# A change to a kernel

A Trainium2 kernel in raw Bass. Each change is traced through the code before it is run; then its result is given, and at the end why.

## The inputs

From the reference program:

~~~python
kernel_name = 'mk_xattn_ffn_d2_seqx_r2_e0c076'
~~~

The reference program's inputs, by name, type and shape:

~~~text
x: float32 [8, 512, 512]
ctx_1024: float32 [8, 77, 512]
mask_BxS2_ik0: int32 [8, 77]
L0_xattn_q_w: float32 [512, 512]
L0_xattn_q_b: float32 [512]
L0_xattn_k_w: float32 [512, 512]
L0_xattn_k_b: float32 [512]
L0_xattn_v_w: float32 [512, 512]
L0_xattn_v_b: float32 [512]
L0_ffn_packed_weight: int32 [65536]
L0_ffn_weight_scale: float32 [1]
L0_ffn_bias: float32 [512]
L1_xattn_Wq: float32 [512, 16, 64]
L1_xattn_bq: float32 [16, 64]
L1_xattn_Wk: float32 [512, 16, 64]
L1_xattn_bk: float32 [16, 64]
L1_xattn_Wv: float32 [512, 16, 64]
L1_xattn_bv: float32 [16, 64]
L1_xattn_Wo: float32 [16, 64, 512]
L1_xattn_bo: float32 [512]
L1_ffn_w_freq_real: float32 [512, 512]
L1_ffn_w_freq_imag: float32 [512, 512]
L1_ffn_bias: float32 [512]
~~~

## The kernel

This version passes the check below. Parts that the changes do not touch are left out, as marked.

~~~python
import numpy as np
import concourse.bass as bass
from concourse import mybir
from contextlib import ExitStack
F32 = mybir.dt.float32
F16 = mybir.dt.float16
BF16 = mybir.dt.bfloat16
I32 = mybir.dt.int32
ALU = mybir.AluOpType
ACT = mybir.ActivationFunctionType
AX = mybir.AxisListType
P = 128
B, S, D = 8, 512, 512
KEYS = 77
ROWS = B * KEYS
NT = S // P
ND = D // P
H0, H1 = 32, 64
D1 = 16 * H1
ND1 = D1 // P
# ... lines 21 to 27 left out
MAGIC = 12582912.0
PS = 256.0
BIG = -1e30
class Count:
    def __init__(self):
        self.base, self.local = 0, 0
# ... lines 34 to 64 stand in the diff
PER_HI = {s: sum(u[0] == s for u in HI_ORDER) for s in STAGES}
class Iteration:
    def __init__(self, i, present):
        self.i, self.present = i, present
        lag = {"W": -1, "X": 0, "Y": 1, "Z": 2}
# ... lines 70 to 75 stand in the diff
            if per.get(s):
                out = out + self.done[s] * per[s]
        return out
    def bank(self, *use):
        k = self.order.index(use)
        return k % 2, self.total(PER) + k
    def hi(self, *use):
        return self.total(PER_HI) + self.hi_order.index(use)
    def unit(self, stage, u):
        k = u + (8 if stage == "Y" and "X" in self.present else 0)
        return self.total({"X": 8, "Y": 8}) + k
# ... lines 87 to 101 left out
def program(nc, x, ctxT, mask, wq0, bq0, wk0, bk0, wv0, bv0, packed, wscale, bf0,
# ... lines 103 to 106 left out
    scr_v1 = nc.dram_tensor("scr_v1", (RC * P, 4, 2 * G * H1), F16, kind="Internal").ap()
    keep = ExitStack()
    with keep:
        def sb(stack, name, shape, dt):
            return stack.enter_context(nc.sbuf_tensor(name, shape, dt))
        k = {}
        k["wq0"] = sb(keep, "wq0_hl", [P, 2, ND, D], F16)
        k["wq1"] = sb(keep, "wq1_hl", [P, 2, ND, D1], F16)
# ... lines 115 to 117 left out
        k["ident"] = sb(keep, "ident", [P, P], F32)
        k["identb"] = sb(keep, "identb", [P, P], BF16)
        k["bq0"] = sb(keep, "bq0_s", [P, ND], F32)
        k["bq1"] = sb(keep, "bq1_s", [P, ND1], F32)
        k["bo"] = sb(keep, "bo_b", [P, D], F32)
        k["bf0"] = sb(keep, "bf0_b", [P, D], F32)
        k["bf1"] = sb(keep, "bf1_b", [P, D], F32)
        k["maskall"] = sb(keep, "maskall", [1, B, KEYS], BF16)
        k["scale"] = sb(keep, "scale", [P, 16], F32)
        k["inv"] = sb(keep, "inv", [P, 16], F32)
        k["factor"] = sb(keep, "factor", [P, 8], F32)
# ... lines 129 to 131 left out
S_CTX, S_WK0, S_WV0, S_WK1A, S_WK1B, S_WV1A, S_WV1B, S_K0, S_V0, S_K1, S_V1, S_WF, S_WQ0, S_WQ1, S_WO, S_M = range(16)
F_E0, F_E1, F_PV0, F_OUT, F_WSC, F_A, F_KV = range(7)
# ... lines 134 to 147 left out
    step(dve.tensor_scalar(k["inv"][:, slot:slot + 1], a, 1.0 / 32.0, None, ALU.mult))
def setup_context(nc, k, ctxT, wk0, bk0, wv0, bv0, wk1, bk1, wv1, bv1, scr_k0, scr_k1, scr_v0, scr_v1):
    here = ExitStack()
    with here:
        def sb(name, shape, dt):
            return here.enter_context(nc.sbuf_tensor(name, shape, dt))
        def sem(name):
            return here.enter_context(nc.semaphore(name))
        stage = sb("a_stage", [P, 2, ND, ROWS], F32)
# ... lines 157 to 172 left out
        W = [(S_CTX, ROWS, ctxT), (S_WK0, D, wk0), (S_WV0, D, wv0), (S_WK1A, D, wk1[:, :, 0:D]), (S_WK1B, D, wk1[:, :, D:D1]),
             (S_WV1A, D, wv1[:, :, 0:D]), (S_WV1B, D, wv1[:, :, D:D1])]
# ... lines 175 to 193 left out
        def _(sp):
            for n, (slot, width, src) in enumerate(W):
                if n >= 2:
                    sp.wait_ge(lo_done, nth[n - 2] + 1)
# ... lines 198 to 248 left out
                step(dve.tensor_tensor(k["factor"][:, F_KV:F_KV + 1], k["inv"][:, S_CTX:S_CTX + 1],
                                       k["inv"][:, slot:slot + 1], ALU.mult))
# ... lines 251 to 350 left out
def setup_weights(nc, k, mask, wq0, bq0, packed, wscale, bf0, wq1, bq1, wo, bo, wf, bf1, dft, eye):
    here = ExitStack()
    with here:
# ... lines 354 to 357 left out
        stage = sb("b_stage", [P, 2, 8 * D], F32)
# ... lines 359 to 368 left out
        bank = here.enter_context(nc.psum_tensor("b_bank", [P, 4, D], F32))
# ... lines 370 to 376 left out
        W = [(S_WF, wf_hl, wf, 2 * ND * D), (S_WQ0, k["wq0"], wq0, ND * D), (S_WQ1, k["wq1"], wq1, ND * D1),
             (S_WO, k["wo"], wo, ND1 * D)]
# ... lines 379 to 405 left out
        def _(dve):
# ... lines 407 to 430 left out
            step(dve.tensor_copy(k["identb"][:, :], k["ident"][:, :]))
# ... lines 432 to 451 left out
            step(dve.tensor_scalar(k["factor"][:, F_A:F_A + 1], k["inv"][:, S_WF:S_WF + 1], 4.0 / D, None, ALU.mult))
            for j in range(ND):
                dve.wait_ge(full, 2 * ND + j + 1)
                dve.tensor_scalar(mf[:, j, :], bank[:, j % 4, :], k["factor"][:, F_A:F_A + 1], None, ALU.mult).then_inc(free, 1)
# ... lines 456 to 462 left out
                    step(dve.tensor_scalar(f, k["inv"][:, a:a + 1], c, None, ALU.mult))
                else:
                    step(dve.tensor_scalar(f, k["inv"][:, a:a + 1], k["inv"][:, b:b + 1], None, ALU.mult))
# ... lines 466 to 473 left out
        def _(act):
            def hi_part(n, slot, src, out):
                act.wait_ge(scale_ready, n + 1)
                act.activation(flat(out, 0), src, ACT.Copy, scale=k["scale"][:, slot:slot + 1]).then_inc(hi_done, 1)
            hi_part(0, S_WF, stage[:, 0, :], wf_hl)
            hi_part(1, S_WQ0, stage[:, 1, 0:ND * D], k["wq0"])
            for j in range(2 * ND):
                act.wait_ge(full, j + 1)
                act.activation(a_hl[:, j // ND, 0, j % ND, :], bank[:, j % 4, :], ACT.Copy, scale=0.25).then_inc(a_hi, 1)
# ... lines 483 to 513 left out
def layers(nc, k, x, scr_k0, scr_k1, scr_v0, scr_v1, out):
    here = ExitStack()
    with here:
        def sb(name, shape, dt):
            return here.enter_context(nc.sbuf_tensor(name, shape, dt))
        def sem(name):
            return here.enter_context(nc.semaphore(name))
        x1 = sb("x1", [P, NT, D], F32)
        x2 = sb("x2", [P, NT, D], F32)
        x2b = sb("x2b", [P, NT, D], F32)
        x3 = sb("x3", [P, NT, D], F32)
        xn = sb("xn", [P, NT, D], F32)
        qi = sb("qi", [P, NT, D], BF16)
        xT = sb("xT", [P, 2, ND, S], F16)
        xT4 = sb("xT4", [P, 2, ND, S], F16)
        qiT = sb("qiT", [P, ND, S], BF16)
        q0T = sb("q0T", [P, 2, ND, S], F16)
        qc = sb("qc", [P, 2, ND1, S], F16)
        prT = sb("prT", [CH, 2, G, 3, S], F16)
        pr = [sb(f"pr{i}", [P, 2, GKP], F32) for i in range(4)]
        kd = sb("kd", [P, 2, ND1, KEYS], F16)
# ... lines 535 to 543 left out
        mean, half = sb("mean", [P, 4, NT], F32), sb("half", [P, 4, NT], F32)
        var, rstd = sb("var", [P, 4, NT], F32), sb("rstd", [P, 4, NT], F32)
        mhalf = sb("mhalf", [P, NT], F32)
        amax, ascale, cscale = sb("amax", [P, NT], F32), sb("ascale", [P, NT], F32), sb("cscale", [P, NT], F32)
        sc = here.enter_context(nc.psum_tensor("scores", [P, 2, 2, D], F32))
        ptb = here.enter_context(nc.psum_tensor("ptb", [P, 2, D], F32))
        wb = here.enter_context(nc.psum_tensor("wb", [P, 2, D], F32))
        dve_step, prep = sem("dve_step"), sem("prep")
        x_loaded, k0_loaded, k1_loaded, v0_loaded, v1_loaded, stored = (sem(n) for n in (
            "x_loaded", "k0_loaded", "k1_loaded", "v0_loaded", "v1_loaded", "stored"))
        k0_ready, k1_ready = sem("k0_ready"), sem("k1_ready")
        bank_full, bank_hi, bank_free = sem("bank_full"), sem("bank_hi"), sem("bank_free")
        scores_full, max_ready, exp_done, sums_ready, probs_ready = (sem(n) for n in (
            "scores_full", "max_ready", "exp_done", "sums_ready", "probs_ready"))
        prT_full, prT_hi, prT_free = sem("prT_full"), sem("prT_hi"), sem("prT_free")
        ln_var = [sem(f"ln_var{i}") for i in range(4)]
        ln_rstd = [sem(f"ln_rstd{i}") for i in range(4)]
        ln_done = [sem(f"ln_done{i}") for i in range(4)]
        x1_biased, x2_biased, x3_biased = sem("x1_biased"), sem("x2_biased"), sem("x3_biased")
        x_v = x.rearrange("b (p t) d -> b p t d", t=NT)
        out_v = out.rearrange("b (p t) d -> b p t d", t=NT)
        PIECES = []
        for hh in range(4):
            r = hh * KEYS
            while r < (hh + 1) * KEYS:
                c = r // CH
                n = min((c + 1) * CH, (hh + 1) * KEYS) - r
# ... lines 571 to 583 stand in the diff
                        sp.dma_start(v0b[r0:r0 + n, c, hh - c, :, :, :].rearrange("p h g d -> p (h g d)"), src).then_inc(v0_loaded, 16)
                    else:
                        src = scr_v1[bass.ds(b * KEYS + k0, n), hh, :]
                        sp.dma_start(v1b[r0:r0 + n, :, :, V1SLOT[hh, c], :].rearrange("p h g d -> p (h g) d"),
                                     src.rearrange("p (q d) -> p q d", d=H1)).then_inc(v1_loaded, 16)
            sp.wait_ge(prep, PREP)
            def body(it, loop):
# ... lines 591 to 606 stand in the diff
            walk(sp, body)
            sp.wait_ge(stored, 16 * B)
        @block.gpsimd
        def _(pool):
# ... lines 611 to 620 left out
            def rstd_of(j, b):
                pool.wait_ge(ln_var[j], b + 1)
                pool.tensor_tensor(rstd[:, j, :], var[:, j, :], mhalf[:, :], ALU.pow).then_inc(ln_rstd[j], 1)
            def normalise(U, n):
                p = pr[n % 4]
                pool.wait_ge(sums_ready, U + 1)
# ... lines 627 to 663 stand in the diff
            act.wait_ge(prep, PREP)
            def hi_part(it, use, o, **kw):
                bank, n = it.bank(*use)
                act.wait_ge(bank_full, n + 1)
                src = wb[:, bank, :]
                if len(o.shape) == 3:
                    src = src.rearrange("p (c n) -> p c n", c=ND)
                act.activation(o, src, **kw).then_inc(bank_hi, 1)
            def transposed(it, stage, t, o):
                hi_part(it, (stage, "t", t), o[:, 0, :, t * P:(t + 1) * P], func=ACT.Copy)
            def exp(it, stage, u):
                U = it.unit(stage, u)
                act.wait_ge(max_ready, U + 1)
                f = F_E0 if stage == "X" else F_E1
                for h in range(8):
                    g, col = h // 4, (h % 4) * KEYS
                    ins = act.activation(pr[u % 4][:, g, col:col + KEYS], sc[:, u % 2, g, col:col + KEYS], ACT.Exp,
                                         bias=bias_e[:, u % 4, h:h + 1], scale=k["factor"][:, f:f + 1],
# ... lines 682 to 688 stand in the diff
                               scale=PS).then_inc(prT_hi, 1)
            def diagonal(layer, it, b):
                kd, kb, n, w = (k0d, k0b, 4, H0) if layer == 0 else (k1d, k1b, 2, H1)
                act.wait_ge(k0_loaded if layer == 0 else k1_loaded, (b + 1) * 16)
                for j in range(n):
                    last = act.activation(kb[j * w:(j + 1) * w, :, :, j, :], kd[j * w:(j + 1) * w, :, :, :], ACT.Copy)
                if layer == 0:
                    act.activation(mrow[:, :, :], k["maskall"][:, bass.ds(b, 1), :].broadcast_to([1, 4, KEYS]), ACT.Copy).then_inc(k0_ready, 1)
                else:
                    last.then_inc(k1_ready, 1)
# ... lines 699 to 734 stand in the diff
            step = Chain(dve, dve_step)
            dve.wait_ge(prep, PREP)
            def ln_stats(j, src, tiles):
                for t in tiles:
                    last = dve.bn_stats(stats[:, j, t, :], src[:, t, :])
                if tiles[-1] == NT - 1:
# ... lines 741 to 749 left out
                    dve.tensor_tensor(var[:, j, :], var[:, j, :], half[:, j, :], ALU.add).then_inc(ln_var[j], 1)
            def ln_apply(j, src, tiles, b, signal=True):
                if tiles[0] == 0:
                    dve.wait_ge(ln_rstd[j], b + 1)
                for t in tiles:
                    ins = dve.tensor_scalar(xn[:, t, :], src[:, t, :], mean[:, j, t:t + 1], rstd[:, j, t:t + 1],
# ... lines 756 to 772 stand in the diff
                src = wb[:, bank, :]
                if len(lo.shape) == 3:
                    src = src.rearrange("p (c n) -> p c n", c=ND)
                if isinstance(bias, float):
                    ins = dve.tensor_tensor(lo, src, hi, ALU.subtract)
                else:
                    ins = dve.scalar_tensor_tensor(out=lo, in0=src, scalar=bias, in1=hi, op0=ALU.add, op1=ALU.subtract)
                ins.then_inc(bank_free, 1)
            def add_to(it, use, o, factor, a):
                bank, n = it.bank(*use)
                dve.wait_ge(bank_full, n + 1)
                dve.scalar_tensor_tensor(out=o, in0=wb[:, bank, :], scalar=factor, in1=a,
                                         op0=ALU.mult, op1=ALU.add).then_inc(bank_free, 1)
            def transposed(it, stage, t, o):
                c = slice(t * P, (t + 1) * P)
                lo_part(it, (stage, "t", t), o[:, 1, :, c], o[:, 0, :, c])
            def four(ap):
                return ap.rearrange("p g (h n) -> p g h n", h=4)
            def maxima(it, stage, u):
                U = it.unit(stage, u)
                dve.wait_ge(scores_full, U + 1)
                s = four(sc[:, u % 2, :, 0:GK])
                m = mx[:, u % 4, :].rearrange("p (g h) -> p g h", g=2)
                step(dve.tensor_reduce(m, s, AX.X, ALU.max))
                f = F_E0 if stage == "X" else F_E1
                dve.tensor_scalar(bias_e[:, u % 4, :], mx[:, u % 4, :], k["factor"][:, f:f + 1], -1.0,
                                  ALU.mult, ALU.mult).then_inc(max_ready, 1)
            def sums(it, stage, u):
                U = it.unit(stage, u)
# ... lines 802 to 808 stand in the diff
                    ins = dve.scalar_tensor_tensor(out=pair[1][:, 3 * g:3 * g + 3], in0=ptb[0:CH, g, 0:3 * P].rearrange("p (c n) -> p c n", c=3),
                                                   scalar=PS, in1=pair[0][:, 3 * g:3 * g + 3], op0=ALU.mult, op1=ALU.subtract)
                ins.then_inc(prT_free, 1)
            f = k["factor"]
            def values0_done(it, t):
                add_to(it, ("X", "pv", t), x1[:, t, :], f[:, F_PV0:F_PV0 + 1], x1[:, t, :])
                dve.wait_ge(bank_free, it.bank("X", "pv", t)[1] + 1)
                ln_stats(1, x1, [t])
            def body(it, loop):
                X, Y, Z, Wb = (it.done[s] for s in "XYZW")
                pres = it.present
# ... lines 820 to 910 stand in the diff
            walk(dve, body)
        @block.tensor
        def _(pe):
            pe.wait_ge(prep, PREP)
            ident, identb = k["ident"], k["identb"]
            def take(it, *use):
                bank, n = it.bank(*use)
# ... lines 918 to 935 stand in the diff
                    ins = products(pe, wb[:, bank, :], lambda h: w[:, h, c, m * P:(m + 1) * P], lambda h: src[:, h, c, :],
# ... lines 937 to 943 stand in the diff
                for gg in range(2):
                    g = 2 * half + gg
                    if stage == "X":
                        o = sc[:, u % 2, gg, 0:GK]
                        pe.matmul(o, ones[:, :], mrow[:, :, :].rearrange("o h n -> o (h n)"), start=True, stop=False)
                        ins = products(pe, o, lambda h: q0T[:, h, g, tok],
                                       lambda h: k0b[:, h, g, :, :].rearrange("p j n -> p (j n)"), False, True)
                    else:
                        for e in range(2):
                            pair = 2 * g + e
# ... lines 954 to 956 left out
            def probs_transpose(it, stage, u):
                U = it.unit(stage, u)
                pe.wait_ge(probs_ready, U + 1)
                if not (isinstance(U, int) and U < 1):
                    pe.wait_ge(prT_free, U)
                for gg in range(2):
                    for c in range(3):
                        ins = pe.transpose(ptb[0:CH, gg, c * P:(c + 1) * P], pr[u % 4][:, gg, c * CH:(c + 1) * CH], ident[:, :])
                ins.then_inc(prT_full, 1)
            def values0(it, t):
                bank = take(it, "X", "pv", t)
                pe.wait_ge(prT_free, it.unit("X", 2 * t + 1) + 1)
                first = True
                for g in range(G):
                    for c in range(3):
                        o = wb[:, bank, g * P + c * H0:g * P + (c + 2) * H0]
                        ins = products(pe, o, lambda h: prT[:, h, g, c, t * P:(t + 1) * P], lambda h: v0b[:, c, :, h, g, :],
                                       first, g == G - 1 and c == 2, skip=True)
                        first = False
# ... lines 976 to 983 stand in the diff
                                   lambda h: prT[:, h, g, c, :], n == 0, n == 1)
# ... lines 985 to 1005 stand in the diff
                ins.then_inc(bank_full, 1)
# ... lines 1007 to 1064 stand in the diff
    c, s = np.cos(a), np.sin(a)
    parts = []
    for m in (c, s, -s):
        hi = m.astype(np.float16)
# ... lines 1069 to 1072 left out
def kernel(**inputs):
# ... lines 1074 to 1112 left out
    for name, v in data.items():
        v = np.ascontiguousarray(v)
        arrays[f"in_{name}"] = v
        args.append(nc.dram_tensor(f"in_{name}", v.shape, mybir.dt.from_np(v.dtype), kind="ExternalInput").ap())
# ... lines 1117 to 1120 left out
~~~

## The check

Each version is built for the chip and then run in the instruction-level simulator with its race detector on. The run must end, and the outputs must be finite and agree with the reference within bounds. A version can fail by a data race, a semaphore race, a deadlock, NaN or inf, wrong values, a read of memory that it has not written, or a refusal by the build. The simulator fills memory that was never written with NaN and refuses most reads of bytes that still belong to an earlier tile.

## Change 1, to the kernel above

~~~diff
--- before.py
+++ after.py
@@ -34,31 +34,17 @@
     def next(self):
         self.local += 1
         return self.base + self.local
-BANK_ORDER = []
-for _s in range(10):
-    if _s < NT:
-        BANK_ORDER.append(("Y", "t", _s))
-    if _s % 2 == 1 and _s < 8:
-        BANK_ORDER.append(("Z", "out", _s // 2))
-    if _s in (4, 6, 8):
-        BANK_ORDER.append(("X", "pv", _s // 2 - 2))
-for _m in range(ND1):
-    BANK_ORDER.append(("Y", "q", _m))
-    if _m == 0:
-        BANK_ORDER.append(("X", "pv", NT - 1))
-    if 3 <= _m < 3 + NT:
-        BANK_ORDER.append(("X", "t", _m - 3))
-for _t in range(NT):
-    BANK_ORDER += [("X", "f", _t), ("Z", "t", _t)]
-F1_STEP = {0: 0, 1: 1, 3: 2, 5: 3}
-T1_STEP = {4: (0, 1), 5: (2, 3)}
-for _s in range(10):
-    if _s in F1_STEP:
-        BANK_ORDER.append(("Z", "f", F1_STEP[_s]))
-    BANK_ORDER += [("W", "t", t) for t in T1_STEP.get(_s, ())]
-    if _s >= 6:
-        BANK_ORDER.append(("W", "q", _s - 6))
-BANK_ORDER += [("Y", "pv", j) for j in range(ND1)]
+A_USES = [[("Y", "t", 0), ("Y", "t", 1)], [("Z", "out", 0)], [("Y", "t", 2), ("Y", "t", 3)], [("Z", "out", 1)],
+          [("X", "pv", 0)], [("Z", "out", 2)], [("X", "pv", 1)], [("Z", "out", 3)],
+          [("X", "pv", 2), ("Y", "q", 0)], [("Y", "q", 1)]]
+M_USES = [("X", "pv", 3), ("Y", "q", 2), ("Z", "t", 0), ("Z", "t", 1), ("Y", "q", 3), ("Z", "t", 2), ("Z", "t", 3), ("Y", "q", 4)]
+B_USES = [[("Y", "q", 5)], [("Y", "q", 6), ("X", "t", 0)], [("Y", "q", 7), ("X", "t", 1)],
+          [("X", "t", 2), ("X", "t", 3), ("Z", "f", 0)], [("X", "f", 0), ("X", "f", 1), ("Z", "f", 1)],
+          [("X", "f", 2), ("X", "f", 3), ("Z", "f", 2)], [("Y", "pv", 0), ("Z", "f", 3)], [("Y", "pv", 1), ("Y", "pv", 2)],
+          [("Y", "pv", 3), ("W", "t", 0), ("W", "t", 1), ("W", "t", 2), ("W", "t", 3)], [("W", "q", 0)]]
+C_USES = [("W", "q", 1), ("Y", "pv", 4), ("W", "q", 2), ("Y", "pv", 5), ("W", "q", 3), ("Y", "pv", 6), ("Y", "pv", 7)]
+BANK_ORDER = sum(A_USES, []) + M_USES + sum(B_USES, []) + C_USES
+AFTER_W = len(BANK_ORDER) - 1 - BANK_ORDER.index(("W", "q", 3))
 HI_ORDER = [u for u in BANK_ORDER if u[:2] in (("Y", "t"), ("Y", "q"), ("Z", "t"), ("W", "t"), ("W", "q"), ("Y", "pv"))]
 STAGES = "XYZW"
 PER = {s: sum(u[0] == s for u in BANK_ORDER) for s in STAGES}
@@ -70,6 +56,8 @@
         self.done = {s: (i - lag[s] if s in present else (0 if isinstance(i, int) and i < lag[s] else B)) for s in STAGES}
         self.order = [u for u in BANK_ORDER if u[0] in present]
         self.hi_order = [u for u in HI_ORDER if u[0] in present]
+    def uses(self, listed):
+        return [u for u in listed if u[0] in self.present]
     def total(self, per):
         out = 0
         for s in STAGES:
@@ -571,13 +559,16 @@
                 PIECES.append((hh, c, r - c * CH, r - hh * KEYS, n))
                 r += n
         V1SLOT = {(0, 0): 0, (1, 0): 1, (1, 1): 3, (2, 1): 4, (2, 2): 6, (3, 2): 7}
+        def unit_place(stage, u):
+            return (u // 2, u % 2) if stage == "X" else (u % NT, u // NT)
         PREP = 7
         block = here.enter_context(nc.Block())
         @block.sync
         def _(sp):
-            def load_kv(layer, b):
+            def load_k(layer, b):
                 scr_k, kl, width = (scr_k0, k0_loaded, 2 * ND * KEYS) if layer == 0 else (scr_k1, k1_loaded, 2 * ND1 * KEYS)
                 sp.dma_start(kd[:, :, :, :].rearrange("p h m n -> p (h m n)")[:, 0:width], scr_k[:, b, :]).then_inc(kl, 16)
+            def load_v(layer, b):
                 for hh, c, r0, k0, n in PIECES:
                     if layer == 0:
                         src = scr_v0[bass.ds(b * KEYS + k0, n), hh, :]
@@ -591,16 +582,20 @@
                 i = it.i
                 if "Y" in it.present:
                     sp.wait_ge(k0_ready, it.done["X"] + 1 if "X" in it.present else B)
+                    load_k(1, it.done["Y"])
                     if not (isinstance(i, int) and i == 1):
                         sp.wait_ge(bank_full, it.bank(*it.order[0])[1])
-                    load_kv(1, it.done["Y"])
+                    load_v(1, it.done["Y"])
                 if "W" in it.present:
+                    if "Y" in it.present:
+                        sp.wait_ge(k1_ready, it.done["Y"] + 1)
+                    load_k(0, it.done["W"])
+                    if "X" in it.present:
+                        sp.wait_ge(bank_full, it.bank("X", "pv", NT - 1)[1] + 1)
+                    load_v(0, it.done["W"])
                     if "X" in it.present:
                         sp.wait_ge(bank_free, it.bank("X", "f", NT - 1)[1] + 1)
-                    if "Y" in it.present:
-                        sp.wait_ge(k1_ready, it.done["Y"] + 1)
                     sp.dma_start(x1[:, :, :], x_v[it.done["W"]]).then_inc(x_loaded, 16)
-                    load_kv(0, it.done["W"])
                 if "Z" in it.present:
                     sp.wait_ge(bank_free, it.bank("Z", "f", NT - 1)[1] + 1)
                     sp.dma_start(out_v[it.done["Z"]], x3[:, :, :]).then_inc(stored, 16)
@@ -627,37 +622,36 @@
                 v = p[:, :, 0:GK].rearrange("p g (h n) -> p g h n", h=4)
                 s = sm[:, n % 4, :].rearrange("p (g h u) -> p g h u", g=2, u=1).broadcast_to([P, 2, 4, KEYS])
                 pool.tensor_tensor(v, v, s, ALU.mult).then_inc(probs_ready, 1)
-            def add_bias(o, a, bias, ready, normed, b):
-                for t in range(NT):
-                    if normed is not None:
-                        pool.wait_ge(normed, NT * b + t + 1)
-                    pool.tensor_tensor(o[:, t, :], a[:, t, :], bias[:, :], ALU.add).then_inc(ready, 1)
+            def add_bias(o, a, bias, ready, normed, b, t):
+                if normed is not None:
+                    pool.wait_ge(normed, NT * b + t + 1)
+                pool.tensor_tensor(o[:, t, :], a[:, t, :], bias[:, :], ALU.add).then_inc(ready, 1)
             def body(it, loop):
                 X, Y, Z, Wb = (it.done[s] for s in "XYZW")
-                if "X" in it.present:
+                pres = it.present
+                if "X" in pres:
                     for u in range(8):
                         normalise(it.unit("X", u), u)
-                if "Z" in it.present:
+                if "Z" in pres:
                     rstd_of(3, Z)
-                if "X" in it.present:
-                    rstd_of(1, X)
-                if "Y" in it.present:
-                    if "Z" in it.present:
-                        pool.wait_ge(bank_free, it.bank("Z", "out", NT - 1)[1] + 1)
-                    add_bias(x2b, x2, k["bo"], x2_biased, None, Y)
-                if "X" in it.present:
-                    add_bias(x1, x1, k["bf0"], x1_biased, ln_done[1], X)
-                if "Z" in it.present:
-                    add_bias(x3, x3, k["bf1"], x3_biased, ln_done[3], Z)
-                if "W" in it.present and "Y" not in it.present:
-                    rstd_of(0, Wb)
-                if "Y" in it.present:
-                    for u in range(8):
-                        if u == 1 and "W" in it.present:
-                            rstd_of(0, Wb)
+                for t in range(NT):
+                    if t == 2 and "X" in pres:
+                        rstd_of(1, X)
+                    if "Y" in pres:
+                        if t == 0 and "Z" in pres:
+                            pool.wait_ge(bank_free, it.bank("Z", "out", NT - 1)[1] + 1)
+                        add_bias(x2b, x2, k["bo"], x2_biased, None, Y, t)
+                for u in range(8):
+                    if "Z" in pres and u < NT:
+                        add_bias(x3, x3, k["bf1"], x3_biased, ln_done[3], Z, u)
+                    if u == 6 and "X" in pres:
+                        rstd_of(2, X)
+                    if u == 7 and "W" in pres:
+                        rstd_of(0, Wb)
+                    if "Y" in pres:
                         normalise(it.unit("Y", u), u)
-                if "X" in it.present:
-                    rstd_of(2, X)
+                    if "X" in pres and u < NT:
+                        add_bias(x1, x1, k["bf0"], x1_biased, ln_done[1], X, u)
             walk(pool, body)
         @block.scalar
         def _(act):
@@ -682,7 +676,7 @@
                                          accum_out=sm[:, u % 4, h:h + 1])
                 ins.then_inc(exp_done, 1)
             def prT_high(it, stage, u):
-                U, t, h = it.unit(stage, u), u // 2, u % 2
+                U, (t, h) = it.unit(stage, u), unit_place(stage, u)
                 act.wait_ge(prT_full, U + 1)
                 o = prT[:, 0, 2 * h:2 * h + 2, :, t * P:(t + 1) * P]
                 act.activation(o, ptb[0:CH, :, 0:3 * P].rearrange("p g (c n) -> p g c n", c=3), ACT.Copy,
@@ -699,36 +693,34 @@
             def body(it, loop):
                 X, Y, Z, Wb = (it.done[s] for s in "XYZW")
                 pres = it.present
-                if "Y" in pres:
-                    diagonal(1, it, Y)
+                def high(use):
+                    stage, what, n = use
+                    if what == "t" and stage != "X":
+                        transposed(it, stage, n, xT4 if stage == "Z" else xT)
+                    elif what == "q":
+                        q, bias = (qc, k["bq1"]) if stage == "Y" else (q0T, k["bq0"])
+                        hi_part(it, use, q[:, 0, n, :], func=ACT.Identity, bias=bias[:, n:n + 1])
+                    elif use[:2] == ("Y", "pv"):
+                        hi_part(it, use, qc[:, 0, n, :], func=ACT.Copy)
+                def softmax(stage, listed, s):
+                    if stage in pres and s >= 2:
+                        prT_high(it, stage, s - 2)
+                    if stage in pres and s < 8:
+                        exp(it, stage, s)
+                    for use in it.uses(listed[s]):
+                        high(use)
                 for s in range(10):
-                    if "X" in pres and s < 8:
-                        exp(it, "X", s)
-                    if "Y" in pres and s < NT:
-                        transposed(it, "Y", s, xT)
-                    if "X" in pres and s >= 2:
-                        prT_high(it, "X", s - 2)
-                if "Y" in pres:
-                    for m in range(ND1):
-                        hi_part(it, ("Y", "q", m), qc[:, 0, m, :], func=ACT.Identity, bias=k["bq1"][:, m:m + 1])
-                if "Z" in pres:
-                    for t in range(NT):
-                        transposed(it, "Z", t, xT4)
+                    softmax("X", A_USES, s)
+                    if s == 3 and "Y" in pres:
+                        diagonal(1, it, Y)
+                for use in it.uses(M_USES):
+                    high(use)
                 for s in range(10):
-                    if "Y" in pres and s < 8:
-                        exp(it, "Y", s)
-                    if "W" in pres:
-                        for t in T1_STEP.get(s, ()):
-                            transposed(it, "W", t, xT)
-                        if s >= 6:
-                            hi_part(it, ("W", "q", s - 6), q0T[:, 0, s - 6, :], func=ACT.Identity, bias=k["bq0"][:, s - 6:s - 5])
-                    if "Y" in pres and s >= 2:
-                        prT_high(it, "Y", s - 2)
-                if "W" in pres:
-                    diagonal(0, it, Wb)
-                if "Y" in pres:
-                    for j in range(ND1):
-                        hi_part(it, ("Y", "pv", j), qc[:, 0, j, :], func=ACT.Copy)
+                    softmax("Y", B_USES, s)
+                    if s == 8 and "W" in pres:
+                        diagonal(0, it, Wb)
+                for use in it.uses(C_USES):
+                    high(use)
             walk(act, body)
         @block.vector
         def _(dve):
@@ -756,17 +748,19 @@
                                             ALU.subtract, ALU.mult)
                     if signal:
                         ins.then_inc(ln_done[j], 1)
-                    else:
-                        step(ins)
-            def quantise(t):
-                a, c = amax[:, t:t + 1], cscale[:, t:t + 1]
-                step(dve.tensor_reduce(a, xn[:, t, :], AX.X, ALU.max, apply_absolute_value=True))
-                step(dve.tensor_scalar(a, a, 1e-5, None, ALU.max))
-                step(dve.tensor_scalar(c, a, k["factor"][:, F_WSC:F_WSC + 1], None, ALU.mult))
-                step(dve.reciprocal(ascale[:, t:t + 1], a))
-                step(dve.tensor_scalar(ascale[:, t:t + 1], ascale[:, t:t + 1], 127.0, None, ALU.mult))
-                step(dve.tensor_scalar(xn[:, t, :], xn[:, t, :], ascale[:, t:t + 1], MAGIC, ALU.mult, ALU.add))
-                dve.tensor_scalar(qi[:, t, :], xn[:, t, :], MAGIC, 127.0, ALU.subtract, ALU.min).then_inc(ln_done[1], 1)
+                return ins
+            def quantise(t, b):
+                pair = slice(t, t + 2)
+                step(ln_apply(1, x1, [t, t + 1], b, signal=False))
+                step(dve.tensor_reduce(amax[:, pair], xn[:, pair, :], AX.X, ALU.max, apply_absolute_value=True))
+                step(dve.tensor_scalar(amax[:, pair], amax[:, pair], 1e-5, None, ALU.max))
+                dve.tensor_scalar(cscale[:, pair], amax[:, pair], k["factor"][:, F_WSC:F_WSC + 1], None, ALU.mult)
+                step(dve.reciprocal(ascale[:, pair], amax[:, pair]))
+                step(dve.tensor_scalar(ascale[:, pair], ascale[:, pair], 127.0, None, ALU.mult))
+                for j in (t, t + 1):
+                    ins = dve.tensor_scalar(xn[:, j, :], xn[:, j, :], ascale[:, j:j + 1], MAGIC, ALU.mult, ALU.add)
+                step(ins)
+                dve.tensor_scalar(qi[:, pair, :], xn[:, pair, :], MAGIC, 127.0, ALU.subtract, ALU.min).then_inc(ln_done[1], 2)
             def lo_part(it, use, lo, hi, bias=0.0):
                 bank, n = it.bank(*use)
                 dve.wait_ge(bank_hi, it.hi(*use) + 1)
@@ -802,7 +796,7 @@
                 dve.wait_ge(exp_done, U + 1)
                 dve.reciprocal(sm[:, u % 4, :], sm[:, u % 4, :]).then_inc(sums_ready, 1)
             def prT_low(it, stage, u):
-                U, t, h = it.unit(stage, u), u // 2, u % 2
+                U, (t, h) = it.unit(stage, u), unit_place(stage, u)
                 dve.wait_ge(prT_hi, U + 1)
                 pair = [prT[:, j, 2 * h:2 * h + 2, :, t * P:(t + 1) * P].rearrange("p g c n -> p (g c) n") for j in range(2)]
                 for g in range(2):
@@ -820,91 +814,76 @@
                 if loop:
                     start = step.count.base + step.count.local
                     step.count.base, step.count.local = start + (it.i - loop[0]) * STEPS_PER_ITERATION, 0
+                def low(use):
+                    stage, what, n = use
+                    if use[:2] == ("X", "t"):
+                        bank, before = it.bank(*use)
+                        dve.wait_ge(bank_full, before + 1)
+                        dve.tensor_copy(qiT[:, :, n * P:(n + 1) * P], wb[:, bank, :].bitcast(BF16)[:, 0:D].rearrange(
+                            "p (c n) -> p c n", c=ND)).then_inc(bank_free, 1)
+                    elif what == "t":
+                        transposed(it, stage, n, xT4 if stage == "Z" else xT)
+                    elif what == "q":
+                        q, bias = (qc, k["bq1"]) if stage == "Y" else (q0T, k["bq0"])
+                        lo_part(it, use, q[:, 1, n, :], q[:, 0, n, :], bias[:, n:n + 1])
+                    elif use[:2] == ("X", "pv"):
+                        values0_done(it, n)
+                    elif use[:2] == ("Y", "pv"):
+                        lo_part(it, use, qc[:, 1, n, :], qc[:, 0, n, :])
+                    elif what == "out":
+                        if n == 0 and not (isinstance(Z, int) and Z == 0):
+                            dve.wait_ge(stored, 16 * Z)
+                        dve.wait_ge(x2_biased, NT * Z + n + 1)
+                        add_to(it, use, x3[:, n, :], f[:, F_OUT:F_OUT + 1], x2b[:, n, :])
+                    elif use[:2] == ("X", "f"):
+                        dve.wait_ge(x1_biased, NT * X + n + 1)
+                        if "Y" in pres:
+                            dve.wait_ge(x2_biased, NT * Y + n + 1)
+                        add_to(it, use, x2[:, n, :], cscale[:, n:n + 1], x1[:, n, :])
+                    else:
+                        dve.wait_ge(x3_biased, NT * Z + n + 1)
+                        add_to(it, use, x3[:, n, :], k["inv"][:, S_M:S_M + 1], x3[:, n, :])
+                def softmax(stage, listed, s):
+                    if stage in pres:
+                        if 1 <= s < 9:
+                            sums(it, stage, s - 1)
+                        if s < 8:
+                            maxima(it, stage, s)
+                        if s >= 2:
+                            prT_low(it, stage, s - 2)
+                    for use in it.uses(listed[s]):
+                        low(use)
                 for s in range(10):
-                    if "X" in pres and s < 8:
-                        maxima(it, "X", s)
-                    if "Y" in pres and s < NT:
-                        transposed(it, "Y", s, xT)
-                    if "X" in pres and 1 <= s < 9:
-                        sums(it, "X", s - 1)
-                    if "Z" in pres and s % 2 == 1 and s < 8:
-                        t = s // 2
-                        if t == 0 and not (isinstance(Z, int) and Z == 0):
-                            dve.wait_ge(stored, 16 * Z)
-                        dve.wait_ge(x2_biased, NT * Z + t + 1)
-                        add_to(it, ("Z", "out", t), x3[:, t, :], f[:, F_OUT:F_OUT + 1], x2b[:, t, :])
-                    if "X" in pres:
-                        if s >= 2:
-                            prT_low(it, "X", s - 2)
-                        if s in (4, 6, 8):
-                            values0_done(it, s // 2 - 2)
-                    if "Z" in pres and s >= 8:
-                        if s == 8:
-                            dve.wait_ge(bank_free, it.bank("Z", "out", NT - 1)[1] + 1)
-                        ln_stats(3, x3, [2 * s - 16, 2 * s - 15])
-                for m in range(ND1):
-                    if "Y" in pres:
-                        lo_part(it, ("Y", "q", m), qc[:, 1, m, :], qc[:, 0, m, :], k["bq1"][:, m:m + 1])
-                    if "X" in pres:
-                        if m == 0:
-                            values0_done(it, NT - 1)
-                        if 2 <= m < 2 + NT:
-                            ln_apply(1, x1, [m - 2], X, signal=False)
-                            quantise(m - 2)
-                        if 3 <= m < 3 + NT:
-                            t = m - 3
-                            bank, n = it.bank("X", "t", t)
-                            dve.wait_ge(bank_full, n + 1)
-                            dve.tensor_copy(qiT[:, :, t * P:(t + 1) * P], wb[:, bank, :].bitcast(BF16)[:, 0:D].rearrange(
-                                "p (c n) -> p c n", c=ND)).then_inc(bank_free, 1)
-                    if "Z" in pres and m >= 6:
-                        if m == 6 and "X" in pres:
+                    softmax("X", A_USES, s)
+                    if "Z" in pres and s == 8:
+                        dve.wait_ge(bank_free, it.bank("Z", "out", NT - 1)[1] + 1)
+                        ln_stats(3, x3, list(range(NT)))
+                    if "Z" in pres and s == 9:
+                        ln_apply(3, x3, list(range(NT)), Z)
+                for n, use in enumerate(M_USES):
+                    if use[0] in pres:
+                        low(use)
+                    if "X" in pres and n == 4:
+                        quantise(0, X)
+                for s in range(10):
+                    if "W" in pres and s == 8:
+                        if "X" in pres:
                             dve.wait_ge(ln_done[1], NT * (X + 1))
-                        ln_apply(3, x3, [2 * m - 12, 2 * m - 11], Z)
-                for t in range(NT):
-                    if "X" in pres:
-                        dve.wait_ge(x1_biased, NT * X + t + 1)
-                        if "Y" in pres:
-                            dve.wait_ge(x2_biased, NT * Y + t + 1)
-                        add_to(it, ("X", "f", t), x2[:, t, :], cscale[:, t:t + 1], x1[:, t, :])
-                    if "Z" in pres:
-                        transposed(it, "Z", t, xT4)
-                for s in range(10):
-                    if "Y" in pres and s < 8:
-                        maxima(it, "Y", s)
-                    if "Z" in pres and s in F1_STEP:
-                        t = F1_STEP[s]
-                        dve.wait_ge(x3_biased, NT * Z + t + 1)
-                        add_to(it, ("Z", "f", t), x3[:, t, :], k["inv"][:, S_M:S_M + 1], x3[:, t, :])
-                    if "Y" in pres and 1 <= s < 9:
-                        sums(it, "Y", s - 1)
-                    if "W" in pres:
-                        if s == 1:
-                            dve.wait_ge(x_loaded, 16 * (Wb + 1))
-                        if s in (1, 2):
-                            ln_stats(0, x1, [2 * s - 2, 2 * s - 1])
-                        if s == 3:
-                            if "Z" in pres:
-                                dve.wait_ge(bank_full, it.bank("Z", "t", NT - 1)[1] + 1)
-                            ln_apply(0, x1, list(range(NT)), Wb)
-                        for t in T1_STEP.get(s, ()):
-                            transposed(it, "W", t, xT)
-                        if s >= 6:
-                            lo_part(it, ("W", "q", s - 6), q0T[:, 1, s - 6, :], q0T[:, 0, s - 6, :], k["bq0"][:, s - 6:s - 5])
-                    if "Y" in pres and s >= 2:
-                        prT_low(it, "Y", s - 2)
-                if "X" in pres:
-                    dve.wait_ge(bank_free, it.bank("X", "f", NT - 1)[1] + 1)
-                    if "W" in pres:
-                        dve.wait_ge(bank_full, it.bank("W", "t", NT - 1)[1] + 1)
-                for j in range(ND1):
-                    if "Y" in pres:
-                        lo_part(it, ("Y", "pv", j), qc[:, 1, j, :], qc[:, 0, j, :])
-                    if "X" in pres:
-                        if j < 4:
-                            ln_stats(2, x2, [j])
-                        else:
-                            ln_apply(2, x2, [j - 4], X)
+                        ln_apply(0, x1, list(range(NT)), Wb)
+                    softmax("Y", B_USES, s)
+                    if "X" in pres and s == 0:
+                        quantise(2, X)
+                    if "X" in pres and s == 5:
+                        dve.wait_ge(bank_free, it.bank("X", "f", NT - 1)[1] + 1)
+                        ln_stats(2, x2, list(range(NT)))
+                    if "W" in pres and s == 7:
+                        dve.wait_ge(x_loaded, 16 * (Wb + 1))
+                        ln_stats(0, x1, list(range(NT)))
+                for n, use in enumerate(C_USES):
+                    if use[0] in pres:
+                        low(use)
+                    if "X" in pres and n < NT:
+                        ln_apply(2, x2, [n], X)
                 if loop:
                     assert step.count.local == STEPS_PER_ITERATION, step.count.local
                     step.count.base, step.count.local = start + (loop[1] - loop[0]) * STEPS_PER_ITERATION, 0
@@ -918,18 +897,18 @@
                 if not (isinstance(n, int) and n < 2):
                     pe.wait_ge(bank_free, n - 1)
                 return bank
-            def transpose_tiles(it, stage, j, b, tiles):
-                for t in tiles:
-                    bank = take(it, stage, "t", t)
-                    pe.wait_ge(ln_done[j], NT * b + t + 1)
-                    for c in range(ND):
-                        if stage == "X":
-                            ins = pe.transpose(wb[:, bank, :].bitcast(BF16)[:, c * P:(c + 1) * P], qi[:, t, c * P:(c + 1) * P], identb[:, :])
-                        else:
-                            ins = pe.transpose(wb[:, bank, c * P:(c + 1) * P], xn[:, t, c * P:(c + 1) * P], ident[:, :])
-                    ins.then_inc(bank_full, 1)
-            def project(it, stage, m, w, cols, src, what="q"):
-                bank = take(it, stage, what, m)
+            def transpose_tile(it, stage, t):
+                j = "WXYZ".index(stage)
+                bank = take(it, stage, "t", t)
+                pe.wait_ge(ln_done[j], NT * it.done[stage] + t + 1)
+                for c in range(ND):
+                    if stage == "X":
+                        ins = pe.transpose(wb[:, bank, :].bitcast(BF16)[:, c * P:(c + 1) * P], qi[:, t, c * P:(c + 1) * P], identb[:, :])
+                    else:
+                        ins = pe.transpose(wb[:, bank, c * P:(c + 1) * P], xn[:, t, c * P:(c + 1) * P], ident[:, :])
+                ins.then_inc(bank_full, 1)
+            def project(it, stage, m, w, src):
+                bank = take(it, stage, "q", m)
                 if m == 0:
                     pe.wait_ge(bank_free, it.bank(stage, "t", NT - 1)[1] + 1)
                 for c in range(ND):
@@ -937,7 +916,7 @@
                                    c == 0, c == ND - 1)
                 ins.then_inc(bank_full, 1)
             def scores(it, stage, u):
-                U, t, half = it.unit(stage, u), u // 2, u % 2
+                U, (t, half) = it.unit(stage, u), unit_place(stage, u)
                 if not (isinstance(U, int) and U < 2):
                     pe.wait_ge(exp_done, U - 1)
                 tok = slice(t * P, (t + 1) * P)
@@ -976,8 +955,8 @@
                 ins.then_inc(bank_full, 1)
             def values1(it, pair):
                 bank = take(it, "Y", "pv", pair)
-                if pair == 0:
-                    pe.wait_ge(prT_free, it.unit("Y", 7) + 1)
+                if pair % 4 == 0:
+                    pe.wait_ge(prT_free, it.unit("Y", pair + 3) + 1)
                 g, e = pair // 2, pair % 2
                 for n, (c, slot) in enumerate(((0, 0), (1, 2)) if e == 0 else ((1, 4), (2, 6))):
                     ins = products(pe, wb[:, bank, :], lambda h: v1b[:, h, g, slot:slot + 2, :].rearrange("p s d -> p (s d)"),
@@ -985,21 +964,21 @@
                 ins.then_inc(bank_full, 1)
             def output(it, t):
                 bank = take(it, "Z", "out", t)
+                if t == 0:
+                    pe.wait_ge(bank_free, it.bank(*it.order[0])[1])
                 for j in range(ND1):
                     ins = products(pe, wb[:, bank, :], lambda h: qc[:, h, j, t * P:(t + 1) * P], lambda h: k["wo"][:, h, j, :],
                                    j == 0, j == ND1 - 1)
                 ins.then_inc(bank_full, 1)
             def ffn0(it, t):
                 bank = take(it, "X", "f", t)
-                if t == 0:
-                    pe.wait_ge(bank_free, it.bank("X", "t", NT - 1)[1] + 1)
+                pe.wait_ge(bank_free, it.bank("X", "t", t)[1] + 1)
                 for c in range(ND):
                     ins = pe.matmul(wb[:, bank, :], qiT[:, c, t * P:(t + 1) * P], k["tern"][:, c, :], start=c == 0, stop=c == ND - 1)
                 ins.then_inc(bank_full, 1)
             def ffn1(it, t):
                 bank = take(it, "Z", "f", t)
-                if t == 0:
-                    pe.wait_ge(bank_free, it.bank("Z", "t", NT - 1)[1] + 1)
+                pe.wait_ge(bank_free, it.bank("Z", "t", t)[1] + 1)
                 for c in range(ND):
                     ins = products(pe, wb[:, bank, :], lambda h: xT4[:, h, c, t * P:(t + 1) * P], lambda h: k["m"][:, h, c, :],
                                    c == 0, c == ND - 1)
@@ -1007,58 +986,51 @@
             def body(it, loop):
                 X, Y, Z, Wb = (it.done[s] for s in "XYZW")
                 pres = it.present
+                def fill(use):
+                    stage, what, n = use
+                    if what == "t":
+                        transpose_tile(it, stage, n)
+                    elif what == "q":
+                        project(it, stage, n, *((k["wq1"], xT) if stage == "Y" else (k["wq0"], xT)))
+                    elif what == "out":
+                        output(it, n)
+                    elif what == "pv":
+                        (values0 if stage == "X" else values1)(it, n)
+                    else:
+                        (ffn0 if stage == "X" else ffn1)(it, n)
+                def softmax(stage, listed, s):
+                    if stage in pres:
+                        if s + 1 < 8:
+                            if stage == "Y" and s + 1 == NT:
+                                pe.wait_ge(bank_free, it.bank("Y", "q", ND1 - 1)[1] + 1)
+                            scores(it, stage, s + 1)
+                        if s >= 2:
+                            probs_transpose(it, stage, s - 2)
+                    for use in it.uses(listed[s]):
+                        fill(use)
                 if "X" in pres:
                     pe.wait_ge(k0_ready, X + 1)
-                    pe.wait_ge(v0_loaded, 16 * len(PIECES) * (X + 1))
-                    pe.wait_ge(bank_free, it.bank(*it.order[0])[1])
-                if "Z" in pres and "X" not in pres:
-                    pe.wait_ge(bank_free, it.bank(*it.order[0])[1])
+                    later = 0 if isinstance(it.i, int) and it.i < 2 else AFTER_W
+                    pe.wait_ge(bank_free, it.bank(*it.order[0])[1] - later)
+                    scores(it, "X", 0)
                 for s in range(10):
-                    if "X" in pres and s < 8:
-                        scores(it, "X", s)
-                    if "Y" in pres and s < NT:
-                        transpose_tiles(it, "Y", 2, Y, [s])
-                    if "Z" in pres and s % 2 == 1 and s < 8:
-                        output(it, s // 2)
-                    if "X" in pres:
-                        if s >= 2:
-                            probs_transpose(it, "X", s - 2)
-                        if s in (4, 6, 8):
-                            values0(it, s // 2 - 2)
-                for m in range(ND1):
-                    if "Y" in pres:
-                        project(it, "Y", m, k["wq1"], D1, xT)
-                    if "X" in pres:
-                        if m == 0:
-                            values0(it, NT - 1)
-                        if 3 <= m < 3 + NT:
-                            transpose_tiles(it, "X", 1, X, [m - 3])
-                for t in range(NT):
-                    if "X" in pres:
-                        ffn0(it, t)
-                    if "Z" in pres:
-                        transpose_tiles(it, "Z", 3, Z, [t])
+                    if s == 4 and "X" in pres:
+                        pe.wait_ge(v0_loaded, 16 * len(PIECES) * (X + 1))
+                    softmax("X", A_USES, s)
+                for use in it.uses(M_USES):
+                    fill(use)
                 if "Y" in pres:
                     pe.wait_ge(k1_ready, Y + 1)
-                    pe.wait_ge(v1_loaded, 16 * len(PIECES) * (Y + 1))
+                    pe.wait_ge(bank_free, it.bank("Y", "q", 3)[1] + 1)
+                    scores(it, "Y", 0)
                 for s in range(10):
-                    if "Y" in pres and s < 8:
-                        if s == 0:
-                            pe.wait_ge(bank_free, it.bank("Y", "q", ND1 - 1)[1] + 1)
-                        scores(it, "Y", s)
-                    if "Z" in pres and s in F1_STEP:
-                        ffn1(it, F1_STEP[s])
-                    if "W" in pres:
-                        transpose_tiles(it, "W", 0, Wb, T1_STEP.get(s, ()))
-                        if s >= 6:
-                            project(it, "W", s - 6, k["wq0"], D, xT)
-                    if "Y" in pres and s >= 2:
-                        probs_transpose(it, "Y", s - 2)
-                if "Y" in pres:
-                    for j in range(ND1):
-                        values1(it, j)
+                    if s == 6 and "Y" in pres:
+                        pe.wait_ge(v1_loaded, 16 * len(PIECES) * (Y + 1))
+                    softmax("Y", B_USES, s)
+                for use in it.uses(C_USES):
+                    fill(use)
             walk(pe, body)
-STEPS_PER_ITERATION = 4 * 3 + 2 * 8 + NT * 7
+STEPS_PER_ITERATION = 4 * 3 + 2 * 8 + NT // 2 * 6
 def constants():
     n = np.arange(D)
     a = 2.0 * np.pi * ((n[:, None] * n[None, :]) % D) / D
~~~

### Trace

1. Hunks in order.
 - BANK_ORDER becomes A_USES, M_USES, B_USES and C_USES, with AFTER_W. It drives the `wb` banks (n % 2) and the counts of `bank_full`, `bank_hi` and `bank_free`.
 - `uses` and `unit_place` are added. Stage Y units now run over t = u % 4, half = u // 4, which touches `prT`, `sc` and `qc`.
 - sync: load_kv splits into load_k (`kd`) and load_v (`v0b`, `v1b`), with moved waits.
 - gpsimd: add_bias goes per tile and the rstd calls are reordered.
 - scalar: `high`, `softmax` and diagonal are moved.
 - vector: quantise works on pairs, ln_stats and ln_apply move, and STEPS_PER_ITERATION changes.
 - tensor: scores run one unit ahead, and the waits of ffn0, ffn1, values1 and output change.

2. Bank list count. A holds Y t 4, Z out 4, X pv 0..2, Y q 0,1, so 13. M holds 8. B holds 1+2+2+3+3+3+2+2+5+1 = 24. C holds 7. The total is 52. By kind: Y t4, q8, pv8 = 20; X pv4, t4, f4 = 12; Z out4, t4, f4 = 12; W t4, q4 = 8. Each use appears once. W q3 is fifth in C, at index 45+4 = 49, so AFTER_W = 51-49 = 2. The two later uses are Y pv 6 and Y pv 7. Each engine emits `it.uses` of the same lists in the same order, so the banks and counts agree.

3. Does DVE's step count hold? Steps per unit in maxima: one, for 16 units. Quantise steps: ln_apply, reduce, max, reciprocal, the 127 scale, and the MAGIC multiply, so six for each of two pairs, which is `NT // 2 * 6` = 12. Old quantise was 7 per tile with the step in ln_apply, hence `NT * 7`; the constant follows. The four ln_stats keep 4*3. The cscale write carries no step. It is read by X f, long after later stepped and semaphore-carrying DVE instructions; whether a completion of a later DVE instruction covers it depends on in-order completion. The MAGIC pair steps only its second instruction, and bn_stats of the passing code steps only the last of several tiles in the same way.

4. Quantise(0) runs after M use n = 4 (Y q3) and quantise(2) after B step 0. ln_apply(1) writes `xn` tiles t, t+1 and, for t = 0 only, waits `ln_rstd[1]`. Who read `xn` before? Z's transposes are M entries at 2, 3, 5, 6, taken from `xn` by PE: "Z t 0,1,2,3". At n = 4 DVE has lowered Z t 0 and 1, each lo_part following bank_hi, which follows bank_full for those tiles. So xn tiles 0 and 1 are free. Quantise(2) follows Z t 2 and 3. Closed.

5. X t transposes read `qi`, with ln_done[1] += 2 per pair. X t 0 waits NT*b+1 and t 1 waits NT*b+2: both met by the first increment. X t 2 and 3 are met by the second. Does Pool's add_bias on x1 wait `ln_done[1]`? Yes, NT*b+t+1. ln_apply(1) of tile t reads x1 before the qi write, chained by steps. Closed. Is qi safe from overwriting? The previous X t reads were lowered in DVE order. Closed.

6. ln_apply(2) in C writes `xn` tiles 0 to 3 (X present). Readers before: W t transposes in B step 8, whose lo_parts DVE finished. Closed. ln_apply(0) at s = 8 writes xn before W t; its guard is `dve.wait_ge(ln_done[1], NT * (X + 1))`, quantise's last write, which read xn. The PE Z t reads were lowered. ln_apply(3) at A step 9 writes xn, whose prior readers are Y t in A steps 0 and 2. Closed. If X is absent at an edge, the earlier xn users are Z or Y tiles lowered by the same DVE order.

7. Does the LN chain deadlock? ln_stats(1) comes per tile in values0_done; X pv 3 is first in M, and var[1] follows. Pool's rstd_of(1) comes at t == 2 in the add_bias(x2b) loop, after rstd_of(3). ln_var[3] is signalled at A step 8, before X pv 3. Quantise waits ln_rstd[1] at n = 4. Pool before it needs add_bias x2b tiles 0 and 1, which wait only `bank_free` of Z out 3, done in A step 7. Is x2 ready for it? x2's last writer is X f of the previous iteration, and ln_apply(2) is later in DVE order; add_bias waits no ln_done[2] (normed None). Y t in A follows ln_done[2], and Pool's Z out wait lies behind those Y t. With Z absent (i = 1), Pool's preceding waits are X's sums and ln_var[1], and tiles t = 0, 1 come after the X units' normalise, which DVE passes after the previous iteration's ln_stats. Closed.

8. Pool's second loop. u = 0: add_bias(x3) waits ln_done[3], given at A 9. Then normalise Y 0 needs sums Y 0, at B step 1 on DVE, and afterwards add_bias(x1, 0) waits ln_done[1], from quantise(0). DVE by B step 1 needs nothing from Pool beyond ln_rstd[1]. x1 tile 2 at u = 2 needs quantise(2), at B step 0's end. DVE at B step 3 needs x3_biased 0 (u = 0); prT_low(Y,1) needs normalise Y 1. At B step 4 X f 0, 1 need x1_biased 0, 1: Pool finishes u = 0, 1 after sums Y 1 at step 2. At step 5 X f 2, 3 need u = 2, 3, whose sums come at steps 3 and 4. Z f 3 is at step 6. Closed.
 rstd_of(2) at u == 6 waits ln_var[2], given at step 5; normalise Y 6 after it is needed at step 8. rstd_of(0) at u == 7 waits ln_var[0], given at step 7 after x_loaded. ln_apply(0) at step 8 precedes softmax(Y, 8), which contains sums(7). Pool before rstd_of(0) needs normalise Y 6, whose sums(6) is at step 7. Closed.
 x_loaded: sync waits `k1_ready`, X pv 3, then v0, then bank_free X f 3 (step 5), so x1 is free and the load reaches step 7. x1 was read by X f only after x1_biased. Closed.

9. Does sync itself block? load_k(1) waits k0_ready X+1, which is ACT's diagonal(0) at B step 8 of the previous iteration. load_k(0) waits k1_ready, ACT at A step 3. ACT there waits k1_loaded, already issued. load_v(1) waits bank_full for all earlier uses, so the previous Y pv reads are complete. load_v(0) waits for X pv 3 full. diagonal(0) writes k0b and mrow at B 8, after X scores; ACT passed exp of X unit 7, so PE's reads are done. diagonal(1) writes k1b at A step 3; the previous Y scores were read, by the same argument. The kd write by load_k(1) is after k0_ready. That increment sits on the mrow activation, later than the kd reads on ACT. Closed on ACT's strict FIFO only as far as start order; the increment is on the last ACT instruction.

10. PE look-ahead. scores(X,0) is issued before A, with wait exp_done U-1, and bank_free of (order[0] count - 2), that is through W q 3. q0T is complete. For U, X unit 0 writes sc slot 0; exp of Y unit 6 is done through exp_done U-1. sc has been read also by maxima, before exp. In A step s, scores(s+1) writes slot (s+1)%2, after exp s-1. The order on PE is scores(s+1), then probs_transpose(s-2). DVE order at step s is sums(s-1), maxima(s), prT_low(s-2). exp(s) needs max_ready s. ACT order is prT_high(s-2), then exp(s). Pool normalise s-2 needs sums s-2, done by DVE at step s-1. No loop appears.
 Slot reuse: `pr[u % 4]` by exp(s) overwrites unit s-4. ACT passed prT_high(s-4) at step s-2, so PE's transpose read is over. `sm[u%4]` is read by Pool at unit s-4, before probs_ready. Closed. At the X to Y switch, exp Y 0 follows prT_high X 7. Closed.

11. Edge iterations: `later = 0` if i is an int below 2. For loop iterations and tail iterations, order[0] exists and the previous iteration includes W if X is present now. Does the previous iteration end with Y pv 6, 7 after W q 3? For i >= 2, Y lag 1 means Y was present at i-1 >= 1. At i = 1, i-1 = 0 has no Y and later 0 is correct. Closed.

12. qc reuse. Y q is written while qc still holds the Y pv output read by Z out. Y q 0 comes at A step 8 of the list, after Z out 3 at step 7. Does ACT's Identity write of qc[:,0,0] wait for PE's output read? PE's Y q 0 follows Z out 3 in order, and its bank_full follows. Closed. Y pv writes qc[:, n]: Y pv 0 is in B step 6, where scores(Y,7) also read qc.

13. Test of that pair of accesses. Units 0..3 are half 0, reading g = 0, 1, pairs 0..3; units 4..7 are half 1, reading pairs 4..7. Y pv 0..3 overwrite qc 0..3, whose readers are units 0..3, finished before. Pair 4 onward is in C, after scores 7. values1(0) waits prT_free of unit 3: probs_transpose(3) at step 5, freed by DVE at step 5. Its prT groups are 0 and 1 over four tiles. Pair 4 waits unit 7. Scores(Y,0) waits Y q 3 free, and scores(Y,4) waits Y q 7, issued at B step 3 after Y q 7 in step 2. Closed. prT rewriting: Y unit 0's prT_high is B step 2 on ACT, after X pv 3 was read by PE; PE's probs_transpose Y 0 follows values0(3). Closed. X prT_high unit 0 in the next A follows PE's transposes, which follow values1(7). Closed.

14. X pv t at A step 4: values0(0) waits prT_free of unit 1. PE's probs_transpose(2) is issued at step 4 before it. DVE's prT_low(2) at step 4 precedes values0_done. Closed. x1 in values0_done was x's residual; ln_apply(0) read it earlier on DVE.

15. xT: Y t writes xT in A, after W q finished reading (PE order, bank_full). W t writes at B 8, after Y q 7. project waits bank_free of t 3. W q 0 is in step 9. xT4: Z t in M is written after Z f 3 of the previous iteration. qiT is written by X t in B, after the previous X f. ffn0 waits X t t; ffn1 waits Z t t. x2: X f 0 overwrites x2 after x2_biased Y; ln_apply(2) read it earlier. x2b: Pool rewrites after Z out 3. Closed. output(0) waits bank_free of order[0], all Y pv lows. That is Y pv 7's lo. Closed.

16. DVE operand forms: the quantise reduce takes `xn[:, pair, :]` along X into [P, 2], the same rank reduction as maxima uses. The qi tensor_scalar on [P,2,D] has two immediates. cscale uses a [P,1] scalar over [P,2]. These are legal. ascale is read as [P,1] after a step. amax is rewritten in the other pair's slice.
 Same-engine hazards: ln_apply(0) waits `ln_done[1]` where X is present, and the ln_stats waits survive. ln_stats(2) waits X f 3 bank_free; ln_stats(3) waits Z out 3. The removed `bank_full` W t wait is covered by lo_part order. cscale is read after ln_done-class waits through X t's bank_full, which follows the increments on the qi write that is later in DVE's queue; cscale is older than stepped instructions waited on.

17. Forecast: no step leaves an open fault. The riskiest new access is the early overwrite of `qc` by ("Y", "pv", 0), closed by its wait for `bank_full` of Y pv 0, which follows scores(Y,7) in PE order. A residual doubt rests on the unstepped cscale write and the left-out lines. The version is expected to pass.

Verdict before the run: it passes the check (chance of passing: 77 in 100).

### Result

The version failed with a data race.

~~~text
RaceCondition: Single-core race (core 0)
WRITE(kd) without proper synchronization with prior op WRITE(kd) that updates k0_loaded to 16, but this WRITE only waited on k0_loaded >= 0. Both are SDMA packets (numbered per (queue, engine) ring, over the whole run, in the order their producers registered them): prior is packets on HWDGE queue of SP (qSPDynamicHW) engines 0,1,2,3,4,5,6,7,8,9,10,11,12,13,14,15 (#12 on engine 0); current is packets on HWDGE queue of SP (qSPDynamicHW) engines 0,1,2,3,4,5,6,7,8,9,10,11,12,13,14,15 (#20 on engine 0): same ring (engine 0), but no packet from #12 up to (not including) #20 carries DMB or WB, and a  [cut]
Prior Instruction I-1519 :  SP DMACopy wait:S[prep]>=7 out=[dt.float16@kd_set:[[1232, 128], [1, 616]]] in=[dt.float16@scr_k0_set:[[4928, 128], [1, 616]]] queue=qSPDynamicHW mode=Copy oob_is_err=True cce_op=AluOpType.bypass single_packet=False ant_dge_precooked=True  update:S[k0_loaded]+=16
Current Instruction I-1527 :  SP DMACopy out=[dt.float16@kd_set:[[1232, 128], [1, 616]]] in=[dt.float16@scr_k0_set+616:[[4928, 128], [1, 616]]] queue=qSPDynamicHW mode=Copy oob_is_err=True cce_op=AluOpType.bypass single_packet=False ant_dge_precooked=True  update:S[k0_loaded]+=16
~~~

## Trying a fix

The message names two SP loads of `kd`, I-1519 and I-1527, the second ordered after `k0_loaded` >= 0 only; its text is cut. The source offset 616 in I-1527 marks `load_k(0, 1)`, issued at i = 0. There X and W are present and Y is not, so the `k1_ready` wait is skipped. The change moved this load above the `bank_free` wait on X f 3, which used to order it. Step 9 assumed that Y was present. The load must follow `diagonal(0)` of batch 0, whose `k0_ready` increment comes after the wait for the old load and the reads of `kd`. The same slip stands at i = B: X is absent, `k0_ready` >= B is already old, and `load_k(1)` now precedes the `bank_full` wait. It needs `k1_ready` >= `done["Y"]` for the previous `kd` contents.

~~~diff
--- before.py
+++ after.py
@@ -583,4 +583,6 @@
                 if "Y" in it.present:
                     sp.wait_ge(k0_ready, it.done["X"] + 1 if "X" in it.present else B)
+                    if "X" not in it.present:
+                        sp.wait_ge(k1_ready, it.done["Y"])
                     load_k(1, it.done["Y"])
                     if not (isinstance(i, int) and i == 1):
@@ -590,4 +592,6 @@
                     if "Y" in it.present:
                         sp.wait_ge(k1_ready, it.done["Y"] + 1)
+                    elif "X" in it.present:
+                        sp.wait_ge(k0_ready, it.done["X"] + 1)
                     load_k(0, it.done["W"])
                     if "X" in it.present:
~~~

Each `kd` load now follows the copies by ACT that waited for the load before it and read its bytes. At i = 0 the count is 1, from the first `diagonal(0)`; at i = B it is B - 1, from `diagonal(1)` one iteration earlier. Both increments need only loads already issued, so no deadlock should arise. The remaining risk is a fault hidden behind this early one, such as the unstepped `cscale` write or an edge in left-out lines. Chance of passing: 77 in 100.

The patched version passed the check.

The run confirms that the reported race is gone and no other shows; the patched version was not run on a chip. The `elif` cures it. The cause's "The same slip stands at i = B" is false: at i = B - 1 sync waits `bank_free` for Z f 3, behind ACT's `diagonal(1)`. Hence the new `k1_ready` wait is redundant.

## Why change 1 failed

The deciding rule comes from the message and from the Trainium skill's DMA page: one queue does not order the writes of two DMAs, so the second must be issued after a wait that follows the first one's completion. Before the change, the `bank_free` wait for X f 3, behind X's scores and so behind `k0_ready`, protected the load at i = 0. A chip would be harmed too (not run): batch 1 could replace batch 0's keys before ACT copies them, and both loads share `k0_loaded`, whose count early completions of the second can fill.

The trace in hindsight. Step 9 went wrong: "load_k(0) waits k1_ready, ACT at A step 3." It took the wait as unconditional, although the printed line stands under `if "Y" in it.present:`. Step 11 treated the edges, but only for PE's `later`.

Taking i = 0 with `lag = {"W": -1, "X": 0, "Y": 1, "Z": 2}` would have shown that the branch is skipped there. Step 1 noted "moved waits" without listing which load lost which.

The same exercise at i = B has to include the waits that sync made one iteration earlier: its Z branch at i = B - 1 already orders the next `load_k(1)`.

The unstepped `cscale` write that step 17 left as a doubt stands in the patched version too, and that version passed the check.

To carry over. When a load is moved ahead of a wait in a software-pipelined body, evaluate every `if stage in present` guard for the first and last iterations, and confirm that each one still has a wait, its own or an earlier one on the same engine, ordering the load after the previous load and the reader of that buffer.
